# A change to a kernel

A Trainium2 kernel in raw Bass. Each change is traced through the code before it is run; then its result is given, and at the end why.

## The inputs

From the reference program:

~~~python
kernel_name = 'mk_xattn_seq_d1_seqx_r4_473709'
_drawn_inputs = setup_inputs
def setup_inputs(seed: int=0):
    np.random.seed(seed)
    _w = jnp.asarray
    def _rec_inputs():
        import jax
        import jax.numpy as jnp
        _rk = jax.random.key(seed)
        x = -0.000125 + 0.9999 * jax.random.normal(jax.random.fold_in(_rk, 1), (2, 512, 512), jnp.float32)
        _lenS = 512 - jax.random.randint(jax.random.fold_in(_rk, 7), (2,), 0, max(1, 512 // 4) + 1, jnp.int32)
        _lenS2 = 1024 - jax.random.randint(jax.random.fold_in(_rk, 8), (2,), 0, max(1, 1024 // 4) + 1, jnp.int32)
        _ctx_1024P = jax.random.normal(jax.random.fold_in(_rk, 11), (2, 16, 256), jnp.float32)
        _ctx_1024c = jax.random.dirichlet(jax.random.fold_in(_rk, 511), 0.3 * jnp.ones((16,), jnp.float32), (2, 1024))
        _ctx_1024t = jnp.einsum('bsk,bkd->bsd', _ctx_1024c, _ctx_1024P)
        _ctx_1024t = _ctx_1024t * jax.lax.rsqrt(jnp.mean(jnp.square(_ctx_1024t)) + 1e-12) * 0.953939
        ctx_1024 = 4.13588e-05 + 0.999923 * (_ctx_1024t + 0.3 * jax.random.normal(jax.random.fold_in(_rk, 611), (2, 1024, 256), jnp.float32))
        return (x, ctx_1024)
    x, ctx_1024 = _rec_inputs()
    def _L0_xattn_setup():
        import jax, jax.numpy as jnp
        import numpy as np
        EPS = 1e-06
        def _rmsnorm(x, w):
            var = jnp.mean(jnp.square(x), axis=-1, keepdims=True)
            return x * jax.lax.rsqrt(var + EPS) * w
        key = jax.random.key(seed)
        ks = jax.random.split(key, 6)
        B, N, M = (4, 1024, 512)
        d_model, memory_dim = (512, 256)
        hidden_states = jax.random.normal(ks[0], (B, N, d_model), dtype=jnp.float32)
        memory = jax.random.normal(ks[1], (B, M, memory_dim), dtype=jnp.float32)
        W_mem = jax.random.normal(ks[2], (d_model, memory_dim), dtype=jnp.float32) / np.sqrt(memory_dim)
        W_gate = jax.random.normal(ks[3], (d_model, 2 * d_model), dtype=jnp.float32) / np.sqrt(2 * d_model)
        b_gate = jax.random.normal(ks[4], (d_model,), dtype=jnp.float32) * 0.01
        norm_w = jnp.ones((d_model,), dtype=jnp.float32)
        return {'hidden_states': hidden_states, 'memory': memory, 'W_mem': W_mem, 'W_gate': W_gate, 'b_gate': b_gate, 'norm_w': norm_w}
    _L0_xattn_all = _L0_xattn_setup()
    _L0_xattn_in = {k: v for k, v in _L0_xattn_all.items() if k in ('W_mem', 'W_gate', 'b_gate', 'norm_w')}
    del _L0_xattn_all
    return {'x': x, 'ctx_1024': ctx_1024, 'L0_xattn_W_mem': _L0_xattn_in['W_mem'], 'L0_xattn_W_gate': _L0_xattn_in['W_gate'], 'L0_xattn_b_gate': _L0_xattn_in['b_gate'], 'L0_xattn_norm_w': _L0_xattn_in['norm_w']}
def setup_inputs(seed=0):
    import zlib
    import numpy as np
    out = dict(_drawn_inputs(seed))
    spreads = {'L0_xattn_norm_w': (1.0, 0.2)}
    factors = {'L0_xattn_b_gate': 53.777}
    for name, (base, spread) in spreads.items():
        noise = np.random.default_rng([zlib.crc32(name.encode()), seed]).standard_normal(out[name].shape)
        drawn = base * np.exp(spread * noise) if base else spread * noise
        out[name] = jnp.asarray(drawn.astype(out[name].dtype))
    for name, factor in factors.items():
        out[name] = (out[name] * factor).astype(out[name].dtype)
    return out
~~~

## The kernel

This version passes the check below.

~~~python
import concourse.bass as bass
from concourse import mybir
from contextlib import ExitStack
def xattn_kernel(nc, xT, ctxT, ctxN, w_mem, w_memT, w_gateT, x_rows, b_gate, norm_w, out):
    f32 = mybir.dt.float32
    f32r = mybir.dt.float32r
    ALU = mybir.AluOpType
    ACT = mybir.ActivationFunctionType
    AXIS = mybir.AxisListType
    P = 128
    B, _, KD, N = xT.shape
    KE, M = ctxT.shape[2:]
    KM = M // P
    D, E = KD * P, KE * P
    T = N // P
    BANK = 512
    SCALE = float(D) ** -0.5
    EPS = 1e-6
    RING = 10
    WARM = 35
    PAIRS = 3
    PROBS = 3
    assert N == BANK and D == BANK and M == 2 * BANK and KE == 2 and T == 4
    ctx = ExitStack()
    with ctx:
        def sb(name, shape, dt=f32):
            return ctx.enter_context(nc.sbuf_tensor(name, shape, dt))
        def pair(name, shape):
            return sb(name + "_hi", shape, f32r), sb(name + "_lo", shape, f32r)
        def sem(name):
            return ctx.enter_context(nc.semaphore(name))
        xT_s = pair("xT", [P, B, KD, N])
        ctxT_s = pair("ctxT", [P, KE, M])
        ctxN_s = pair("ctxN", [P, KM, E])
        wm_s = pair("wm", [P, KE, KD, P])
        wmT_s = pair("wmT", [P, KE, D])
        wgT_s = pair("wgT", [P, 2 * KD, D])
        qT_s = pair("qT", [P, KE, N])
        pT_s = pair("pT", [P, KM, N])
        aT_s = [w[:, KD:KD + KE] for w in wgT_s]
        wcT_s = [w[:].rearrange("p c k n -> p c (k n)") for w in wm_s]
        ring = sb("ring", [P, RING, BANK])
        probs = sb("probs", [P, PROBS, M])
        ident = sb("ident", [P, P])
        warm = sb("warm", [P, P], mybir.dt.bfloat16)
        one = sb("one", [P, 1])
        table = sb("table", [P, 1])
        bias = sb("bias", [P, D])
        gain = sb("gain", [P, D])
        xr = sb("xr", [P, 2, D])
        gate = sb("gate", [P, 2, 1 + D])
        squares = sb("squares", [P, 1 + D])
        res = sb("res", [P, 2, D])
        neg_max = sb("neg_max", [P, B * T])
        row_sum = sb("row_sum", [P, B * T])
        inv_sum = sb("inv_sum", [P, B * T])
        mean_sq = sb("mean_sq", [P, B * T])
        left_sq = sb("left_sq", [P, 1])
        rstd = sb("rstd", [P, B * T])
        neg_half = sb("neg_half", [P, 1])
        wide = ctx.enter_context(nc.psum_tensor("wide", [P, PAIRS, 2, BANK], f32))
        acc = ctx.enter_context(nc.psum_tensor("acc", [P, 2, BANK], f32))
        blocks = []
        index_of = {}
        def block(key, src, operand, *place):
            hi, lo = (o[(slice(None), *place)] for o in operand)
            index_of[key] = len(blocks)
            blocks.append((src, hi, lo, key))
        def wm_block(c, half):
            ks = slice(half * KD // 2, (half + 1) * KD // 2)
            block(("wm", c, half), w_mem[:, c, ks], wm_s, c, ks)
        def xT_block(b, k):
            block(("xT", b, k), xT[b, :, k], xT_s, b, k)
        def ctxT_block(b, c, h):
            cols = slice(h * BANK, (h + 1) * BANK)
            block(("ctxT", b, c, h), ctxT[b, :, c, cols], ctxT_s, c, cols)
        def ctxN_block(b, j):
            rows = slice(2 * j, 2 * j + 2)
            block(("ctxN", b, j), ctxN[b, :, rows], ctxN_s, rows)
        def wgT_block(k):
            block(("wgT", k), w_gateT[:, k], wgT_s, k)
        wm_block(0, 0)
        xT_block(0, 0)
        xT_block(0, 1)
        wm_block(1, 0)
        wm_block(0, 1)
        xT_block(0, 2)
        xT_block(0, 3)
        wm_block(1, 1)
        for h in range(2):
            for c in range(KE):
                ctxT_block(0, c, h)
        for k in range(KD):
            xT_block(1, k)
        for k in range(KD, 2 * KD):
            wgT_block(k)
        for j in range(KM // 2):
            ctxN_block(0, j)
        for h in range(2):
            for c in range(KE):
                ctxT_block(1, c, h)
        for k in range(KD):
            wgT_block(k)
        for c in range(KE):
            block(("wmT", c), w_memT[:, c], wmT_s, c)
        for j in range(KM // 2):
            ctxN_block(1, j)
        NB = len(blocks)
        LAST = B * T - 1
        HALVES = (slice(0, D // 2), slice(D // 2, D))
        def slot(i):
            hi = blocks[i][1]
            if len(hi.shape) == 2:
                return ring[:, i % RING, 0:hi.shape[1]]
            a, c = hi.shape[1:]
            return ring[:, i % RING, 0:a * c].rearrange("p (a c) -> p a c", a=a)
        FIRST_ON_POOL = 28
        dve_lo = list(range(FIRST_ON_POOL))
        pool_lo = list(range(FIRST_ON_POOL, NB))
        loaded = [sem(f"loaded{i}") for i in range(NB)]
        vec_loaded = sem("vec_loaded")
        x_loaded = [sem(f"x_loaded{i}") for i in range(2)]
        stored = [sem(f"stored{i}") for i in range(2)]
        warm_set, one_set, neg_half_set = sem("warm_set"), sem("one_set"), sem("neg_half_set")
        eps_set = sem("eps_set")
        ones_set, ident_set = sem("ones_set"), sem("ident_set")
        act_ready = sem("act_ready")
        hi_act, lo_dve, lo_pool = sem("hi_act"), sem("lo_dve"), sem("lo_pool")
        q_sum, scores_sum, wc_sum, a_sum = sem("q_sum"), sem("scores_sum"), sem("wc_sum"), sem("a_sum")
        ga_sum, mc_sum, mc_half = sem("ga_sum"), sem("mc_sum"), sem("mc_half")
        turned = sem("turned")
        q_hi, q_lo = sem("q_hi"), sem("q_lo")
        maxed, exped, summed = sem("maxed"), sem("exped"), sem("summed")
        inv_done, normed = sem("inv_done"), sem("normed")
        pT_hi, pT_lo = sem("pT_hi"), sem("pT_lo")
        wc_hi, wc_lo = sem("wc_hi"), sem("wc_lo")
        a_hi, a_lo = sem("a_hi"), sem("a_lo")
        arg_done, tanh_done = sem("arg_done"), sem("tanh_done")
        gated, fused = sem("gated"), sem("fused")
        gated_half, fused_half = sem("gated_half"), sem("fused_half")
        squared, left_squared = sem("squared"), sem("left_squared")
        rstd_done, res_done = sem("rstd_done"), sem("res_done")
        last_gained, last_res = sem("last_gained"), sem("last_res")
        def nth_tile(b, t):
            return T * b + t + 1
        def nth_chunk(b, c):
            return KE * b + c + 1
        uses = [("scores", 0), ("scores", 1), ("scores", 2), ("turn", 0), ("scores", 3), ("turn", 1),
                ("turn", 2), ("turn", 3), ("wc", 0)]
        for t in range(T):
            uses += [("scores", T + t), ("gate", t), ("turn", T + t)]
        uses += [("gate", T + t) for t in range(T)]
        def banks(kind, j):
            return uses.index((kind, j)) % PAIRS
        def wait_banks(eng, kind, j):
            n = uses.index((kind, j)) - PAIRS
            if n < 0:
                return
            kind, i = uses[n]
            if kind == "scores":
                eng.wait_ge(exped, i + 1)
            elif kind == "turn":
                eng.wait_ge(pT_lo, i + 1)
            elif kind == "wc":
                eng.wait_ge(wc_lo, KE)
            else:
                eng.wait_ge(gated, i + 1)
        def wait_hi(eng, i):
            eng.wait_ge(hi_act, i + 1)
        def wait_lo(eng, i):
            if i < FIRST_ON_POOL:
                eng.wait_ge(lo_dve, dve_lo.index(i) + 1)
            else:
                eng.wait_ge(lo_pool, pool_lo.index(i) + 1)
        def wait_place(eng, key):
            if key[0:2] == ("ctxT", 1):
                eng.wait_ge(scores_sum, T)
            if key[0:2] == ("ctxN", 1):
                eng.wait_ge(a_sum, nth_chunk(0, KE - 1))
        block_ctx = ctx.enter_context(nc.Block())
        @block_ctx.sync
        def _(sp):
            def load_x(j):
                sp.dma_start(xr[:, j % 2], x_rows[j]).then_inc(x_loaded[j % 2], 16)
            for i, (src, _, _, key) in enumerate(blocks):
                if i >= RING:
                    wait_hi(sp, i - RING)
                    wait_lo(sp, i - RING)
                sp.dma_start(slot(i), src).then_inc(loaded[i], 16)
                if key == ("ctxT", 1, KE - 1, 1):
                    sp.dma_start(bias[:], b_gate.partition_broadcast(P)).then_inc(vec_loaded, 16)
                    sp.dma_start(gain[:], norm_w.partition_broadcast(P)).then_inc(vec_loaded, 16)
                    load_x(0)
                    load_x(1)
            for j in range(LAST):
                sp.wait_ge(res_done, j + 1)
                sp.dma_start(out[j], res[:, j % 2]).then_inc(stored[j % 2], 16)
                if j + 2 < B * T:
                    load_x(j + 2)
            sp.wait_ge(last_res, 1)
            sp.dma_start(out[LAST], res[:, LAST % 2]).then_inc(stored[LAST % 2], 16)
            for done in stored:
                sp.wait_ge(done, 16 * B * T // 2)
        @block_ctx.gpsimd
        def _(pool):
            nc.gpsimd.memset(neg_half[:], -0.5).then_inc(neg_half_set, 1)
            nc.gpsimd.memset(ident[:], 1.0).then_inc(ones_set, 1)
            pool.wait_ge(ones_set, 1)
            nc.gpsimd.affine_select(ident[:], ident[:], [[-1, P]], ALU.is_equal, 0.0, base=0,
                                    channel_multiplier=1).then_inc(ident_set, 1)
            def split_lo(i):
                _, hi, lo, key = blocks[i]
                wait_hi(pool, i)
                wait_place(pool, key)
                nc.gpsimd.tensor_tensor(lo, slot(i), hi.bitcast(f32), ALU.subtract).then_inc(lo_pool, 1)
            def norm_factor(j):
                pool.wait_ge(squared, j + 1)
                col = slice(j, j + 1)
                nc.gpsimd.tensor_tensor(rstd[:, col], mean_sq[:, col], neg_half[:], ALU.pow)\
                    .then_inc(rstd_done, 1)
            for i in pool_lo:
                split_lo(i)
            pool.wait_ge(neg_half_set, 1)
            for j in range(B * T):
                norm_factor(j)
        @block_ctx.scalar
        def _(act):
            act.wait_ge(one_set, 1)
            nc.scalar.activation(table[:], one[:], ACT.Exp).then_inc(act_ready, 1)
            def split_hi(*ids):
                for i in ids:
                    _, hi, _, key = blocks[i]
                    act.wait_ge(loaded[i], 16)
                    wait_place(act, key)
                    nc.scalar.activation(hi, slot(i), ACT.Copy).then_inc(hi_act, 1)
            def query_hi(b, c):
                act.wait_ge(q_sum, nth_chunk(b, c))
                if b:
                    act.wait_ge(scores_sum, T)
                nc.scalar.activation(qT_s[0][:, c], acc[:, c], ACT.Copy, scale=SCALE).then_inc(q_hi, 1)
            def exponentials(j):
                act.wait_ge(maxed, j + 1)
                if j >= PROBS:
                    act.wait_ge(turned, j - PROBS + 1)
                nc.scalar.activation(probs[:, j % PROBS].rearrange("p (h m) -> p h m", h=2),
                                     wide[:, banks("scores", j)], ACT.Exp, bias=neg_max[:, j:j + 1],
                                     accum_out=row_sum[:, j:j + 1]).then_inc(exped, 1)
            def turned_hi(j):
                act.wait_ge(turned, j + 1)
                if j == T:
                    act.wait_ge(a_sum, nth_chunk(0, KE - 1))
                rows = slice(j % T * P, (j % T + 1) * P)
                nc.scalar.activation(pT_s[0][:, :, rows],
                                     wide[:, banks("turn", j)].rearrange("p h (k n) -> p (h k) n", n=P),
                                     ACT.Copy).then_inc(pT_hi, 1)
            def weight_hi(c):
                act.wait_ge(wc_sum, c + 1)
                nc.scalar.activation(wcT_s[0][:, c], wide[:, banks("wc", 0), c], ACT.Copy).then_inc(wc_hi, 1)
            def attended_hi(b, c):
                act.wait_ge(a_sum, nth_chunk(b, c))
                if b:
                    act.wait_ge(mc_sum, nth_tile(b - 1, T - 1))
                nc.scalar.activation(aT_s[0][:, c], acc[:, c], ACT.Copy).then_inc(a_hi, 1)
            def gate_tanh(j):
                act.wait_ge(arg_done, j + 1)
                nc.scalar.activation(gate[:, j % 2, 1:], gate[:, j % 2, 1:], ACT.Tanh, scale=0.5)\
                    .then_inc(tanh_done, 1)
            def mean_square(j):
                act.wait_ge(fused, j + 1)
                if j == 0:
                    act.wait_ge(eps_set, 1)
                nc.scalar.activation(squares[:], gate[:, j % 2], ACT.Square, scale=SCALE,
                                     accum_out=mean_sq[:, j:j + 1]).then_inc(squared, 1)
            split_hi(0, 1, 2, 3, 4, 5, 6, 7, 8, 9)
            query_hi(0, 0)
            query_hi(0, 1)
            split_hi(10, 11, 12, 13)
            exponentials(0)
            split_hi(14, 15)
            exponentials(1)
            split_hi(16)
            exponentials(2)
            turned_hi(0)
            split_hi(17)
            exponentials(3)
            turned_hi(1)
            split_hi(18, 19, 20)
            query_hi(1, 0)
            turned_hi(2)
            split_hi(21, 22)
            query_hi(1, 1)
            turned_hi(3)
            split_hi(23)
            weight_hi(0)
            split_hi(24, 25)
            weight_hi(1)
            split_hi(*range(26, 34))
            attended_hi(0, 0)
            attended_hi(0, 1)
            split_hi(*range(34, NB))
            for t in range(T):
                if t:
                    turned_hi(T + t - 1)
                    mean_square(t - 1)
                exponentials(T + t)
                gate_tanh(t)
            turned_hi(LAST)
            mean_square(T - 1)
            for c in range(KE):
                attended_hi(1, c)
            for j in range(T, LAST):
                gate_tanh(j)
                mean_square(j)
            gate_tanh(LAST)
            act.wait_ge(fused_half, 1)
            nc.scalar.activation(squares[:, 0:1 + D // 2], gate[:, LAST % 2, 0:1 + D // 2], ACT.Square,
                                 scale=SCALE, accum_out=left_sq[:]).then_inc(left_squared, 1)
        @block_ctx.vector
        def _(dve):
            nc.vector.memset(warm[:].bitcast(mybir.dt.uint32), 0).then_inc(warm_set, 1)
            nc.vector.memset(one[:], 1.0).then_inc(one_set, 1)
            nc.vector.memset(gate[:, :, 0:1], (EPS * D) ** 0.5).then_inc(eps_set, 1)
            def split_lo(*ids):
                for i in ids:
                    _, hi, lo, key = blocks[i]
                    wait_hi(dve, i)
                    wait_place(dve, key)
                    nc.vector.tensor_tensor(lo, slot(i), hi.bitcast(f32), ALU.subtract).then_inc(lo_dve, 1)
            def query_lo(b, c):
                dve.wait_ge(q_hi, nth_chunk(b, c))
                nc.vector.scalar_tensor_tensor(out=qT_s[1][:, c], in0=acc[:, c], scalar=SCALE,
                                               in1=qT_s[0][:, c].bitcast(f32), op0=ALU.mult,
                                               op1=ALU.subtract).then_inc(q_lo, 1)
            def row_max(j):
                dve.wait_ge(scores_sum, j + 1)
                nc.vector.reduce_max(neg_max[:, j:j + 1], wide[:, banks("scores", j)], AXIS.XY,
                                     negate=True).then_inc(maxed, 1)
            def normalize(j):
                dve.wait_ge(exped, j + 1)
                nc.vector.reciprocal(inv_sum[:, j:j + 1], row_sum[:, j:j + 1]).then_inc(inv_done, 1)
                dve.wait_ge(inv_done, j + 1)
                nc.vector.tensor_scalar(probs[:, j % PROBS], probs[:, j % PROBS], inv_sum[:, j:j + 1], None,
                                        ALU.mult).then_inc(normed, 1)
            def turned_lo(j):
                dve.wait_ge(pT_hi, j + 1)
                rows = slice(j % T * P, (j % T + 1) * P)
                nc.vector.tensor_tensor(pT_s[1][:, :, rows],
                                        wide[:, banks("turn", j)].rearrange("p h (k n) -> p (h k) n", n=P),
                                        pT_s[0][:, :, rows].bitcast(f32), ALU.subtract).then_inc(pT_lo, 1)
            def weight_lo(c):
                dve.wait_ge(wc_hi, c + 1)
                nc.vector.tensor_tensor(wcT_s[1][:, c], wide[:, banks("wc", 0), c],
                                        wcT_s[0][:, c].bitcast(f32), ALU.subtract).then_inc(wc_lo, 1)
            def attended_lo(b, c):
                dve.wait_ge(a_hi, nth_chunk(b, c))
                nc.vector.tensor_tensor(aT_s[1][:, c], acc[:, c], aT_s[0][:, c].bitcast(f32),
                                        ALU.subtract).then_inc(a_lo, 1)
            def gate_arg(j):
                if j == 0:
                    dve.wait_ge(vec_loaded, 32)
                dve.wait_ge(ga_sum, j + 1)
                if j >= 2:
                    dve.wait_ge(squared, j - 1)
                    dve.wait_ge(res_done, j - 1)
                nc.vector.tensor_tensor(gate[:, j % 2, 1:], wide[:, banks("gate", j), 0], bias[:], ALU.add)\
                    .then_inc(arg_done, 1)
            def gated_context(j):
                dve.wait_ge(tanh_done, j + 1)
                dve.wait_ge(mc_sum, j + 1)
                nc.vector.scalar_tensor_tensor(out=gate[:, j % 2, 1:], in0=gate[:, j % 2, 1:], scalar=1.0,
                                               in1=wide[:, banks("gate", j), 1], op0=ALU.add,
                                               op1=ALU.mult).then_inc(gated, 1)
            def fuse(j):
                dve.wait_ge(gated, j + 1)
                dve.wait_ge(x_loaded[j % 2], 16 * (j // 2 + 1))
                nc.vector.scalar_tensor_tensor(out=gate[:, j % 2, 1:], in0=gate[:, j % 2, 1:],
                                               scalar=0.5, in1=xr[:, j % 2],
                                               op0=ALU.mult, op1=ALU.add).then_inc(fused, 1)
            def finish(j):
                dve.wait_ge(rstd_done, j + 1)
                if j >= 2:
                    dve.wait_ge(stored[j % 2], 16 * (j // 2))
                nc.vector.scalar_tensor_tensor(out=res[:, j % 2], in0=gate[:, j % 2, 1:],
                                               scalar=rstd[:, j:j + 1], in1=gain[:],
                                               op0=ALU.mult, op1=ALU.mult).then_inc(res_done, 1)
            def finish_last():
                n = LAST % 2
                row = gate[:, n, 1:]
                dve.wait_ge(x_loaded[n], 16 * (LAST // 2 + 1))
                dve.wait_ge(tanh_done, LAST + 1)
                for h, cols in enumerate(HALVES):
                    dve.wait_ge(mc_half, h + 1)
                    nc.vector.scalar_tensor_tensor(out=row[:, cols], in0=row[:, cols], scalar=1.0,
                                                   in1=acc[:, h, cols], op0=ALU.add,
                                                   op1=ALU.mult).then_inc(gated_half, 1)
                    dve.wait_ge(gated_half, h + 1)
                    nc.vector.scalar_tensor_tensor(out=row[:, cols], in0=row[:, cols], scalar=0.5,
                                                   in1=xr[:, n, cols], op0=ALU.mult,
                                                   op1=ALU.add).then_inc(fused_half, 1)
                dve.wait_ge(fused_half, 2)
                dve.wait_ge(left_squared, 1)
                nc.vector.tensor_tensor_reduce(squares[:, 1 + D // 2:], row[:, HALVES[1]], row[:, HALVES[1]],
                                               1.0 / D, left_sq[:], ALU.mult, ALU.add,
                                               mean_sq[:, LAST:]).then_inc(squared, 1)
                dve.wait_ge(stored[n], 16 * (LAST // 2))
                nc.vector.tensor_tensor(res[:, n], row, gain[:], ALU.mult).then_inc(last_gained, 1)
                dve.wait_ge(last_gained, 1)
                dve.wait_ge(rstd_done, LAST + 1)
                nc.vector.tensor_scalar(res[:, n], res[:, n], rstd[:, LAST:], None, ALU.mult)\
                    .then_inc(last_res, 1)
            split_lo(0, 1, 2, 3, 4, 5, 6, 7, 8, 9)
            query_lo(0, 0)
            query_lo(0, 1)
            split_lo(10, 11, 12, 13)
            row_max(0)
            split_lo(14, 15)
            row_max(1)
            normalize(0)
            split_lo(16)
            row_max(2)
            normalize(1)
            split_lo(17)
            row_max(3)
            turned_lo(0)
            normalize(2)
            normalize(3)
            turned_lo(1)
            split_lo(18, 19, 20)
            query_lo(1, 0)
            turned_lo(2)
            split_lo(21, 22)
            query_lo(1, 1)
            turned_lo(3)
            split_lo(23)
            weight_lo(0)
            split_lo(24, 25)
            weight_lo(1)
            split_lo(26, 27)
            attended_lo(0, 0)
            attended_lo(0, 1)
            for t in range(T):
                if t:
                    turned_lo(T + t - 1)
                row_max(T + t)
                if t:
                    finish(t - 1)
                normalize(T + t)
                gate_arg(t)
                gated_context(t)
                fuse(t)
            turned_lo(LAST)
            finish(T - 1)
            for c in range(KE):
                attended_lo(1, c)
            for j in range(T, LAST):
                gate_arg(j)
                gated_context(j)
                fuse(j)
                if j > T:
                    finish(j - 1)
            gate_arg(LAST)
            finish(LAST - 1)
            finish_last()
        @block_ctx.tensor
        def _(pe):
            HI, LO = 0, 1
            def keep_warm(n):
                for _ in range(n):
                    nc.tensor.matmul(wide[:, PAIRS - 1, 1, 0:P], warm[:], warm[:], start=True, stop=True)
            def queries(b, c, ks):
                if b and ks[0] == 0:
                    pe.wait_ge(q_lo, nth_chunk(b - 1, c))
                for k in ks:
                    wm_i, xT_i = index_of["wm", c, 2 * k // KD], index_of["xT", b, k]
                    for left, right in ((HI, HI), (LO, HI), (HI, LO)):
                        if (left, right) == (HI, HI):
                            wait_hi(pe, wm_i)
                            wait_hi(pe, xT_i)
                        elif left == LO:
                            wait_lo(pe, wm_i)
                        else:
                            wait_lo(pe, xT_i)
                        last = nc.tensor.matmul(acc[:, c], wm_s[left][:, c, k], xT_s[right][:, b, k],
                                                start=(k == 0 and (left, right) == (HI, HI)),
                                                stop=(k == KD - 1 and (left, right) == (HI, LO)))
                if ks[-1] == KD - 1:
                    last.then_inc(q_sum, 1)
            def scores(j):
                b, t = j // T, j % T
                rows = slice(t * P, (t + 1) * P)
                wait_banks(pe, "scores", j)
                for h in range(2):
                    cols = slice(h * BANK, (h + 1) * BANK)
                    for c in range(KE):
                        i = index_of["ctxT", b, c, h]
                        for left, right in ((HI, HI), (HI, LO), (LO, HI)):
                            if t == 0:
                                if (left, right) == (HI, HI):
                                    wait_hi(pe, i)
                                    pe.wait_ge(q_hi, nth_chunk(b, c))
                                elif right == LO:
                                    wait_lo(pe, i)
                                else:
                                    pe.wait_ge(q_lo, nth_chunk(b, c))
                            last = nc.tensor.matmul(wide[:, banks("scores", j), h], qT_s[left][:, c, rows],
                                                    ctxT_s[right][:, c, cols],
                                                    start=(c == 0 and (left, right) == (HI, HI)),
                                                    stop=(c == KE - 1 and left == LO))
                last.then_inc(scores_sum, 1)
            def turn(j):
                if j == 0:
                    pe.wait_ge(ident_set, 1)
                wait_banks(pe, "turn", j)
                pe.wait_ge(normed, j + 1)
                by_position = wide[:, banks("turn", j)].rearrange("p h (k n) -> p (h k) n", n=P)
                for k in range(KM):
                    last = nc.tensor.transpose(by_position[:, k], probs[:, j % PROBS, k * P:(k + 1) * P],
                                               ident[:])
                last.then_inc(turned, 1)
            def gate_weights():
                wait_banks(pe, "wc", 0)
                for c in range(KE):
                    for left, right in ((HI, HI), (HI, LO), (LO, HI)):
                        for k in range(KD):
                            i = index_of["wgT", KD + k]
                            if c == 0 and (left, right) == (HI, HI):
                                wait_hi(pe, i)
                            if c == 0 and right == LO:
                                wait_lo(pe, i)
                            last = nc.tensor.matmul(wide[:, banks("wc", 0), c], wm_s[left][:, c, k],
                                                    wgT_s[right][:, KD + k],
                                                    start=(k == 0 and (left, right) == (HI, HI)),
                                                    stop=(k == KD - 1 and left == LO))
                    last.then_inc(wc_sum, 1)
            def attended(b):
                if b == 0:
                    pe.wait_ge(q_lo, nth_chunk(1, KE - 1))
                else:
                    pe.wait_ge(a_lo, nth_chunk(b - 1, KE - 1))
                pe.wait_ge(pT_hi, nth_tile(b, T - 1))
                pe.wait_ge(pT_lo, nth_tile(b, T - 1))
                for k in range(KM):
                    i = index_of["ctxN", b, k // 2]
                    for left, right in ((HI, HI), (HI, LO), (LO, HI)):
                        if (left, right) == (HI, HI):
                            wait_hi(pe, i)
                        elif left == LO:
                            wait_lo(pe, i)
                        for c in range(KE):
                            last = nc.tensor.matmul(acc[:, c], ctxN_s[left][:, k, c * P:(c + 1) * P],
                                                    pT_s[right][:, k],
                                                    start=(k == 0 and (left, right) == (HI, HI)),
                                                    stop=(k == KM - 1 and left == LO))
                            if k == KM - 1 and left == LO:
                                last.then_inc(a_sum, 1)
            def gate_from_x(j):
                b, rows = j // T, slice(j % T * P, (j % T + 1) * P)
                wait_banks(pe, "gate", j)
                for left, right in ((HI, HI), (HI, LO), (LO, HI)):
                    for k in range(KD):
                        if j == 0 and (left, right) == (HI, HI):
                            wait_hi(pe, index_of["wgT", k])
                        if j == 0 and right == LO:
                            wait_lo(pe, index_of["wgT", k])
                        nc.tensor.matmul(wide[:, banks("gate", j), 0], xT_s[left][:, b, k, rows],
                                         wgT_s[right][:, k],
                                         start=(k == 0 and (left, right) == (HI, HI)), stop=False)
            def from_attended(j):
                b, rows = j // T, slice(j % T * P, (j % T + 1) * P)
                if j % T == 0:
                    pe.wait_ge(a_lo, nth_chunk(b, KE - 1))
                if j == 0:
                    pe.wait_ge(wc_lo, KE)
                for left, right in ((HI, HI), (HI, LO), (LO, HI)):
                    for c in range(KE):
                        last = nc.tensor.matmul(wide[:, banks("gate", j), 0], aT_s[left][:, c, rows],
                                                wcT_s[right][:, c], start=False,
                                                stop=(left == LO and c == KE - 1))
                last.then_inc(ga_sum, 1)
                for h, cols in enumerate(HALVES if j == LAST else (slice(0, D),)):
                    context = acc[:, h, cols] if j == LAST else wide[:, banks("gate", j), 1]
                    for left, right in ((HI, HI), (HI, LO), (LO, HI)):
                        for c in range(KE):
                            if j == 0 and (left, right) == (HI, HI):
                                wait_hi(pe, index_of["wmT", c])
                            if j == 0 and right == LO:
                                wait_lo(pe, index_of["wmT", c])
                            last = nc.tensor.matmul(context, aT_s[left][:, c, rows],
                                                    wmT_s[right][:, c, cols],
                                                    start=(c == 0 and (left, right) == (HI, HI)),
                                                    stop=(left == LO and c == KE - 1))
                    last.then_inc(mc_half if j == LAST else mc_sum, 1)
            pe.wait_ge(warm_set, 1)
            keep_warm(WARM)
            for ks in (range(0, KD // 2), range(KD // 2, KD)):
                for c in range(KE):
                    queries(0, c, ks)
            scores(0)
            scores(1)
            scores(2)
            turn(0)
            scores(3)
            turn(1)
            queries(1, 0, range(KD))
            turn(2)
            queries(1, 1, range(KD))
            turn(3)
            gate_weights()
            attended(0)
            for t in range(T):
                scores(T + t)
                gate_from_x(t)
                from_attended(t)
                turn(T + t)
            gate_from_x(T)
            gate_from_x(T + 1)
            attended(1)
            gate_from_x(T + 2)
            from_attended(T)
            from_attended(T + 1)
            gate_from_x(LAST)
            from_attended(T + 2)
            from_attended(LAST)
def kernel(x, ctx_1024, L0_xattn_W_mem, L0_xattn_W_gate, L0_xattn_b_gate, L0_xattn_norm_w):
    import numpy as np
    import concourse.bacc as bacc
    from concourse.bass_utils import run_bass_kernel_spmd
    P = 128
    x, mem, wm, wg = (np.asarray(a) for a in (x, ctx_1024, L0_xattn_W_mem, L0_xattn_W_gate))
    B, N, D = x.shape
    M, E = mem.shape[1:]
    KD, KE, KM = D // P, E // P, M // P
    arrays = {
        "xT": x.reshape(B, N, KD, P).transpose(0, 3, 2, 1),
        "ctxT": mem.reshape(B, M, KE, P).transpose(0, 3, 2, 1),
        "ctxN": mem.reshape(B, KM, P, E).transpose(0, 2, 1, 3),
        "w_mem": wm.reshape(KD, P, KE, P).transpose(1, 2, 0, 3),
        "w_memT": wm.reshape(D, KE, P).transpose(2, 1, 0),
        "w_gateT": wg.reshape(D, 2 * KD, P).transpose(2, 1, 0),
        "x_rows": x.reshape(B * N // P, P, D),
        "b_gate": np.asarray(L0_xattn_b_gate),
        "norm_w": np.asarray(L0_xattn_norm_w),
    }
    arrays = {name: np.ascontiguousarray(a) for name, a in arrays.items()}
    nc = bacc.Bacc("TRN2", target_bir_lowering=False, num_devices=1)
    args = [nc.dram_tensor(name, a.shape, mybir.dt.from_np(a.dtype), kind="ExternalInput").ap()
            for name, a in arrays.items()]
    out = nc.dram_tensor("out", (B * N // P, P, D), mybir.dt.float32, kind="ExternalOutput").ap()
    xattn_kernel(nc, *args, out)
    r = run_bass_kernel_spmd(nc, [arrays], core_ids=[0])
    return r.results[0]["out"].reshape(B, N, D)
~~~

## The check

Each version is built for the chip and then run in the instruction-level simulator with its race detector on. The run must end, and the outputs must be finite and agree with the reference within bounds. A version can fail by a data race, a semaphore race, a deadlock, NaN or inf, wrong values, a read of memory that it has not written, or a refusal by the build. The simulator fills memory that was never written with NaN and refuses most reads of bytes that still belong to an earlier tile. The race detector takes semaphore waits and drains, with what follows from them, as order. Queue order serves between TensorE's matmuls and transposes, except in the row-tile case below; on another engine it does not order a compute instruction's write after an earlier compute instruction's read, whatever the distance. It also counts as data races, when nothing orders them, two engines on one PSUM bank and 32-partition quadrant, reads included; two matmuls from different row tiles of one tiling mode into one bank and quadrant; and two Pool instructions in which different Q7 cores both read or both write the same 16 partitions, the cores being counted from each operand's start partition. A wait on an engine's compute instruction covers its earlier compute instructions. Most reads of SBUF or PSUM bytes last written under another tensor's name are refused, padding included.

## Change 1, to the kernel above

~~~diff
--- before.py
+++ after.py
@@ -107,7 +107,8 @@
             ctxN_block(1, j)
         NB = len(blocks)
         LAST = B * T - 1
-        HALVES = (slice(0, D // 2), slice(D // 2, D))
+        PARTS = (slice(0, D - P), slice(D - P, D))
+        SIDES = (slice(0, D // 2), slice(D // 2, D))
         def slot(i):
             hi = blocks[i][1]
             if len(hi.shape) == 2:
@@ -127,7 +128,7 @@
         act_ready = sem("act_ready")
         hi_act, lo_dve, lo_pool = sem("hi_act"), sem("lo_dve"), sem("lo_pool")
         q_sum, scores_sum, wc_sum, a_sum = sem("q_sum"), sem("scores_sum"), sem("wc_sum"), sem("a_sum")
-        ga_sum, mc_sum, mc_half = sem("ga_sum"), sem("mc_sum"), sem("mc_half")
+        ga_sum, mc_sum, mc_part = sem("ga_sum"), sem("mc_sum"), sem("mc_part")
         turned = sem("turned")
         q_hi, q_lo = sem("q_hi"), sem("q_lo")
         maxed, exped, summed = sem("maxed"), sem("exped"), sem("summed")
@@ -137,10 +138,11 @@
         a_hi, a_lo = sem("a_hi"), sem("a_lo")
         arg_done, tanh_done = sem("arg_done"), sem("tanh_done")
         gated, fused = sem("gated"), sem("fused")
-        gated_half, fused_half = sem("gated_half"), sem("fused_half")
+        gated_part, fused_part = sem("gated_part"), sem("fused_part")
         squared, left_squared = sem("squared"), sem("left_squared")
         rstd_done, res_done = sem("rstd_done"), sem("res_done")
-        last_gained, last_res = sem("last_gained"), sem("last_res")
+        last_gained, last_left, last_right = sem("last_gained"), sem("last_left"), sem("last_right")
+        stored_left, stored_right = sem("stored_left"), sem("stored_right")
         def nth_tile(b, t):
             return T * b + t + 1
         def nth_chunk(b, c):
@@ -193,14 +195,17 @@
                     load_x(0)
                     load_x(1)
             for j in range(LAST):
+                if j + 2 < B * T:
+                    sp.wait_ge(fused, j + 1)
+                    load_x(j + 2)
                 sp.wait_ge(res_done, j + 1)
                 sp.dma_start(out[j], res[:, j % 2]).then_inc(stored[j % 2], 16)
-                if j + 2 < B * T:
-                    load_x(j + 2)
-            sp.wait_ge(last_res, 1)
-            sp.dma_start(out[LAST], res[:, LAST % 2]).then_inc(stored[LAST % 2], 16)
-            for done in stored:
-                sp.wait_ge(done, 16 * B * T // 2)
+            sp.wait_ge(last_left, 1)
+            sp.dma_start(out[LAST, :, SIDES[0]], res[:, LAST % 2, SIDES[0]]).then_inc(stored_left, 16)
+            for j, done in enumerate(stored):
+                sp.wait_ge(done, 16 * (B * T // 2 - j))
+            sp.wait_ge(stored_left, 16)
+            sp.wait_ge(stored_right, 16)
         @block_ctx.gpsimd
         def _(pool):
             nc.gpsimd.memset(neg_half[:], -0.5).then_inc(neg_half_set, 1)
@@ -312,9 +317,16 @@
                 gate_tanh(j)
                 mean_square(j)
             gate_tanh(LAST)
-            act.wait_ge(fused_half, 1)
-            nc.scalar.activation(squares[:, 0:1 + D // 2], gate[:, LAST % 2, 0:1 + D // 2], ACT.Square,
+            act.wait_ge(fused_part, 1)
+            left = slice(0, 1 + PARTS[0].stop)
+            nc.scalar.activation(squares[:, left], gate[:, LAST % 2, left], ACT.Square,
                                  scale=SCALE, accum_out=left_sq[:]).then_inc(left_squared, 1)
+            right = res[:, LAST % 2, SIDES[1]]
+            act.wait_ge(last_gained, 2)
+            act.wait_ge(rstd_done, LAST + 1)
+            nc.scalar.activation(right, right, ACT.Copy, scale=rstd[:, LAST:]).then_inc(last_right, 1)
+            act.wait_ge(last_right, 1)
+            nc.scalar.dma_start(out[LAST, :, SIDES[1]], right).then_inc(stored_right, 16)
         @block_ctx.vector
         def _(dve):
             nc.vector.memset(warm[:].bitcast(mybir.dt.uint32), 0).then_inc(warm_set, 1)
@@ -388,26 +400,28 @@
                 row = gate[:, n, 1:]
                 dve.wait_ge(x_loaded[n], 16 * (LAST // 2 + 1))
                 dve.wait_ge(tanh_done, LAST + 1)
-                for h, cols in enumerate(HALVES):
-                    dve.wait_ge(mc_half, h + 1)
+                for i, cols in enumerate(PARTS):
+                    dve.wait_ge(mc_part, i + 1)
                     nc.vector.scalar_tensor_tensor(out=row[:, cols], in0=row[:, cols], scalar=1.0,
-                                                   in1=acc[:, h, cols], op0=ALU.add,
-                                                   op1=ALU.mult).then_inc(gated_half, 1)
-                    dve.wait_ge(gated_half, h + 1)
+                                                   in1=acc[:, i, cols], op0=ALU.add,
+                                                   op1=ALU.mult).then_inc(gated_part, 1)
+                    dve.wait_ge(gated_part, i + 1)
                     nc.vector.scalar_tensor_tensor(out=row[:, cols], in0=row[:, cols], scalar=0.5,
                                                    in1=xr[:, n, cols], op0=ALU.mult,
-                                                   op1=ALU.add).then_inc(fused_half, 1)
-                dve.wait_ge(fused_half, 2)
+                                                   op1=ALU.add).then_inc(fused_part, 1)
+                dve.wait_ge(fused_part, 2)
                 dve.wait_ge(left_squared, 1)
-                nc.vector.tensor_tensor_reduce(squares[:, 1 + D // 2:], row[:, HALVES[1]], row[:, HALVES[1]],
-                                               1.0 / D, left_sq[:], ALU.mult, ALU.add,
+                nc.vector.tensor_tensor_reduce(squares[:, 1 + PARTS[1].start:], row[:, PARTS[1]],
+                                               row[:, PARTS[1]], 1.0 / D, left_sq[:], ALU.mult, ALU.add,
                                                mean_sq[:, LAST:]).then_inc(squared, 1)
                 dve.wait_ge(stored[n], 16 * (LAST // 2))
-                nc.vector.tensor_tensor(res[:, n], row, gain[:], ALU.mult).then_inc(last_gained, 1)
+                for cols in SIDES:
+                    nc.vector.tensor_tensor(res[:, n, cols], row[:, cols], gain[:, cols], ALU.mult)\
+                        .then_inc(last_gained, 1)
                 dve.wait_ge(last_gained, 1)
                 dve.wait_ge(rstd_done, LAST + 1)
-                nc.vector.tensor_scalar(res[:, n], res[:, n], rstd[:, LAST:], None, ALU.mult)\
-                    .then_inc(last_res, 1)
+                nc.vector.tensor_scalar(res[:, n, SIDES[0]], res[:, n, SIDES[0]], rstd[:, LAST:], None,
+                                        ALU.mult).then_inc(last_left, 1)
             split_lo(0, 1, 2, 3, 4, 5, 6, 7, 8, 9)
             query_lo(0, 0)
             query_lo(0, 1)
@@ -456,9 +470,10 @@
                 gate_arg(j)
                 gated_context(j)
                 fuse(j)
-                if j > T:
+                if T < j < LAST - 1:
                     finish(j - 1)
             gate_arg(LAST)
+            finish(LAST - 2)
             finish(LAST - 1)
             finish_last()
         @block_ctx.tensor
@@ -577,7 +592,7 @@
                                                 wcT_s[right][:, c], start=False,
                                                 stop=(left == LO and c == KE - 1))
                 last.then_inc(ga_sum, 1)
-                for h, cols in enumerate(HALVES if j == LAST else (slice(0, D),)):
+                for h, cols in enumerate(PARTS if j == LAST else (slice(0, D),)):
                     context = acc[:, h, cols] if j == LAST else wide[:, banks("gate", j), 1]
                     for left, right in ((HI, HI), (HI, LO), (LO, HI)):
                         for c in range(KE):
@@ -589,7 +604,7 @@
                                                     wmT_s[right][:, c, cols],
                                                     start=(c == 0 and (left, right) == (HI, HI)),
                                                     stop=(left == LO and c == KE - 1))
-                    last.then_inc(mc_half if j == LAST else mc_sum, 1)
+                    last.then_inc(mc_part if j == LAST else mc_sum, 1)
             pe.wait_ge(warm_set, 1)
             keep_warm(WARM)
             for ks in (range(0, KD // 2), range(KD // 2, KD)):
~~~

### Trace

Step 1. The hunks, in order.
- `HALVES` becomes `PARTS` (0:384, 384:512) and `SIDES` (0:256, 256:512).
- Semaphores: `mc_half` becomes `mc_part`, and `gated_half`/`fused_half` become `gated_part`/`fused_part`. `last_res` gives way to `last_left`, `last_right`, `stored_left` and `stored_right`.
- SP loop: `load_x(j + 2)` moves ahead of the store and waits on `fused`. The last store covers only the left side, and the closing waits change.
- ScalarE tail: the partial square covers 1+384 columns. A Copy scales the right side of `res`, and a DMA is issued from this queue.
- `finish_last`: part widths, the reduce width, two gain multiplies, and the scaling of the left side only.
- VectorE main sequence: the guard on `finish(j - 1)` narrows, and `finish(LAST - 2)` goes after `gate_arg(LAST)`.
- TensorE: `PARTS` and `mc_part` in `from_attended`.

Step 2. PARTS in TensorE and VectorE. For j = 7, `context = acc[:, h, cols]` uses bank 0 columns 0:384 and bank 1 columns 384:512. Each has its own start flag and its own bank. VectorE reads `acc[:, i, cols]` after `mc_part >= i + 1`, so it reads bank 0 while the PE writes bank 1. Widths match `wmT_s[right][:, c, cols]`. Nothing is disturbed here.

Step 3. SP loop. Is the overwrite of `xr[:, j % 2]` ordered after its read? `fuse(j)` reads it and increments `fused`, and `sp.wait_ge(fused, j + 1)` stands before `load_x(j + 2)`. That orders the pair. `fuse(j)` itself waits for `x_loaded[j % 2] >= 16 * (j // 2 + 1)`, so only one load per semaphore is open at a time. `fused` is incremented by `fuse(0)` to `fuse(6)`, and the largest wait is 6, at j = 5. The guard and the counts agree.

Step 4. Can the new SP order starve VectorE? `load_x(2)` is issued at j = 0 after `fused >= 1`, from `fuse(0)`, which needs only the initial load. `load_x(5)` is issued at j = 3, after `res_done >= 3` and `fused >= 4`; `finish(2)` runs at t = 3 and `fuse(3)` later in the same trip. `load_x(6)` is at j = 4, after `res_done >= 4` (`finish(3)`, after the t loop) and `fused >= 5` (`fuse(4)`). `load_x(7)` is at j = 5, after `res_done >= 5` (`finish(4)`) and `fused >= 6` (`fuse(5)`). All of those come before `fuse(6)`, so the loads themselves go out.

Step 5. The VectorE sequence after the t loop, with T = 4 and LAST = 7. The loop is `for j in range(T, LAST)`, j = 4, 5, 6, and the guard is now `if T < j < LAST - 1`, that is 4 < j < 6.
- Before the loop: `finish(0)`, `finish(1)`, `finish(2)` in the t loop and `finish(T - 1)` = `finish(3)`. `res_done` reaches 4.
- j = 4: `gate_arg(4)` waits for `squared >= 3` and `res_done >= 3`. Then `gated_context(4)` and `fuse(4)`. No finish.
- j = 5: `gate_arg(5)` waits for `squared >= 4` and `res_done >= 4`, met. `fuse(5)`, then `finish(4)`. `res_done` reaches 5.
- j = 6: `gate_arg(6)` waits for `squared >= 5` and `res_done >= 5`, met by `finish(4)`. `fuse(6)`. The guard is false, so `finish(5)` is not issued.
- After the loop: `gate_arg(7)`, then `finish(5)`, `finish(6)`, `finish_last()`.

Step 6. What does `gate_arg(7)` need? Its lines are outside the diff and remain `if j >= 2: dve.wait_ge(squared, j - 1)` and `dve.wait_ge(res_done, j - 1)`. With j = 7 the second is `res_done >= 6`. The only increment of `res_done` is at the end of `finish`, by 1 each, and `finish(0)` to `finish(4)` have given 5. The sixth belongs to `finish(5)`, which `finish(LAST - 2)` places behind this very wait in the same VectorE stream. The engine executes its own stream in order, so the wait never passes.

Step 7. Could any other engine raise `res_done`? SP only waits on it; Pool increments `rstd_done`; ScalarE's new tail increments `last_right` and `stored_right`. None does. In the previous order j = 6 issued `finish(5)` before `gate_arg(7)`, giving 6 in time. The move is therefore the cause, and it holds on every schedule.

The wait guards a real reuse as well: `gate[:, 1, 1:]` holds row 5 until `finish(5)` reads it, and `gate_arg(7)` writes the same slot.

Step 8. What the others do when this happens. ScalarE completes `mean_square(6)` and stops in `gate_tanh(7)` at `arg_done >= 8`. SP stores `out[4]`, issues `load_x(7)` and stops at `res_done >= 6`. The PE has no VectorE dependency left beyond the bank waits: `gate_from_x(LAST)` needs `wait_banks` for the bank's former user, an earlier gate tile already gated, so it finishes. Pool finishes `norm_factor(6)` and stops at `squared >= 8`. Nothing frees VectorE.

Step 9. The ScalarE tail, briefly. `left` is 0:385 of `squares` and `gate`, including the epsilon column; the reduce writes `squares[:, 385:]`, 128 columns, matching `PARTS[1]`. The Copy with `scale=rstd[:, LAST:]` is a per-partition operand, which the Trainium skill's ScalarE page allows as a `[128,1]` pointer scale. It waits for `last_gained >= 2` and `rstd_done >= 8`; the DMA waits on `last_right`.

The left multiply waits for only `last_gained >= 1`, which the first SIDES multiply meets, and it reads only that side. The two increments come from one engine in order. No fault appears.

Step 10. Closing waits. `stored[0]` must reach 16 * 4 for rows 0, 2, 4, 6, and `stored[1]` 16 * 3 for rows 1, 3, 5. The counts match the stores, with row 7 on the two new semaphores.

Step 11. Weighing. The parts, sides, loads and stores hold together, and no access seen before the stall is unordered. The self-wait in Step 6 is certain: `gate_arg(7)` waits for a sixth `res_done` that only the later `finish(5)` can give. The forecast is that the run stops in a deadlock with VectorE at that wait.

Verdict before the run: it deadlocks (chance of passing: 2 in 100).

### Result

The version deadlocked.

~~~text
DeadlockException: Deadlock detected!
simulate(): machine quiescent with 10 timeline(s) still parked — deadlock:
  Core 0: DVE waits for an instruction of its own.
  Core 0: DVE is stuck at I-649 (TensorTensor, kernel.py:377): res_done (Sem183) is 5 and must be >= 6. DVE I-652 (TensorScalarPtr, kernel.py:395) would add 1, but comes 2 instructions after this wait, on the same engine; 1 more instruction would add to it.
  Core 0: PE is stuck at I-1437 (EventSemaphore, just after kernel.py:603): barrier_Pool_Activation_PE_DVE_SP_release (Sem97) is 0 and must be >= 1. PL I-1444 (EventSemaphore) would add 4, but comes 4 instructions after I-228, where PL is stuck.
  Core 0: PL is stuck at I-228 (TensorTensor, kernel.py:224): squared (Sem180) is 7 and must be >= 8. DVE I-1447 (ISA, kernel.py:414) would add 1, but comes 12 instructions after I-649, where DVE is stuck.
  Core 0: SP is stuck at I-173 (DMACopy, kernel.py:202): res_done (Sem183) is 5 and must be >= 6. DVE I-652 (TensorScalarPtr, kernel.py:395) would add 1, but comes 2 instructions after I-649, where DVE is stuck; 1 more instruction would add to it.
  Core 0: ACT is stuck at I-409 (Activation, kernel.py:271): arg_done (Sem174) is 7 and must be >= 8. DVE I-649 (TensorTensor, kernel.py:377) would add 1, but DVE is stuck at it.
~~~

## Trying a fix

Step 6 found this: DVE's I-649 is `gate_arg(LAST)`, stuck with `res_done` at 5 of 6, while I-652 in `finish(LAST - 2)` comes two instructions later. Row 5 must leave `gate[:, 1]` first, so the repair moves that call ahead and leaves the wait alone.

~~~diff
--- before.py
+++ after.py
@@ -473,6 +473,6 @@
                 if T < j < LAST - 1:
                     finish(j - 1)
+            finish(LAST - 2)
             gate_arg(LAST)
-            finish(LAST - 2)
             finish(LAST - 1)
             finish_last()
~~~

With `finish(5)` first, `res_done` reaches 6 before `gate_arg(7)`. `finish(5)` needs `rstd_done >= 6`, fed through `fuse(5)`, and `stored[1] >= 32`, fed by rows 1 and 3, so no new cycle arises. SP then reaches the store of row 6, and `stored[1]` ends at 48. The remaining risk is the tail that the stall hid, chiefly the ScalarE Copy with a per-partition scale and the split stores; their counts and ranges agree. Chance of passing: 91 in 100.

The patched version passed the check.

The pass confirms that `finish(5)` ahead of `gate_arg(7)` frees VectorE, and that the split tail then runs through; the patched version was not run on a chip. It cures the deadlock. It gives up one part of the change: `finish(LAST - 2)` is back before `gate_arg(LAST)`, so VectorE's calls follow their old order. The parts, sides, early `load_x` and ScalarE tail stay, but no run tested each alone.

## Why change 1 failed

An engine runs its own stream in order, so an increment placed behind a wait cannot satisfy that wait. In the passing kernel the same wait line was safe because `if j > T: finish(j - 1)` ran `finish(5)` at j = 6, before `gate_arg(LAST)`.

The rule comes from the code and the message. On a chip (not run) the harm is the same: the Trainium skill's TensorE page calls VectorE's queue strict FIFO, and its page on hangs names unsatisfiable semaphore waits as a cause.

The trace in hindsight. Steps 5 and 6 decided it, and both hold: the count of `finish` calls issued before `gate_arg(7)` is one short. Step 8's stopping points also match the message: ScalarE at `arg_done`, Pool at `squared`, SP at `res_done`, and the PE past its matmuls, parked at the closing barrier. The split parts, the early `load_x` and the ScalarE tail, examined in Steps 2, 3, 4, 9 and 10, are kept by the patched version, which passed.

To carry over. When a call that increments a semaphore is moved later in an engine's own sequence, count the increments issued before each wait on that semaphore in the same stream, including waits inside helpers that the diff does not show.
